# A change to a kernel

A Trainium2 kernel in raw Bass. Each change is traced through the code before it is run; then its result is given, and at the end why.

## The inputs

From the reference program:

~~~python
kernel_name = 'mk_gnn_ffn_d1_gnn_r8_7c9049'
~~~

The reference program's inputs, by name, type and shape:

~~~text
x: float32 [1250, 512]
src: int32 [20000]
dst: int32 [20000]
L0_gnn_W_self: float32 [512, 512]
L0_gnn_W_neigh: float32 [512, 512]
L0_gnn_bias: float32 [512]
L0_gnn_gamma: float32 [512]
L0_gnn_beta: float32 [512]
L0_ffn_router_w: float32 [64, 512]
L0_ffn_bias: float32 [64]
L0_ffn_shared_w_gate: float32 [2, 256, 512]
L0_ffn_shared_w_up: float32 [2, 256, 512]
L0_ffn_shared_w_down: float32 [2, 512, 256]
L0_ffn_w_gate: float32 [64, 256, 512]
L0_ffn_w_up: float32 [64, 256, 512]
L0_ffn_w_down: float32 [64, 512, 256]
~~~

## The kernel

This version passes the check below. Parts that the changes do not touch are left out, as marked.

~~~python
from contextlib import ExitStack
# ... lines 2 to 7 stand in the diff
U32 = mybir.dt.uint32
ALU = mybir.AluOpType
ACT = mybir.ActivationFunctionType
AX = mybir.AxisListType
P = 128
N, D, E, F = 1250, 512, 64, 256
TOPK = 6
SH = 2
CAP = N * TOPK * 2 // E
NT = -(-N // P)
NPAD = NT * P
LAST = N - (NT - 1) * P
DC, FC = D // P, F // P
EPS = 1e-5
EDGES, EP = 20000, 125
ET = EDGES // EP
EH = ET // 2
G = 8
NG = ET // G
DEG = NPAD - 1
# ... lines 28 to 37 stand in the diff
    def mark(self, ins):
        ins.then_inc(self.sem, 1)
        self.n += 1
    def wait(self):
        self.eng.wait_ge(self.sem, self.n)
# ... lines 43 to 47 left out
def gnn_moe(nc, x, src, dst, w_self, w_neigh, bias, gamma, beta, router_w, router_b,
            shared_gu, shared_down, expert_w, out):
    ctx = ExitStack()
    with ctx:
        def sb(name, shape, dt):
# ... lines 53 to 74 stand in the diff
        gamma_b = sb("gamma_b", [P, D], F32)
        beta_b = sb("beta_b", [P, D], F32)
        xn = sb("xn", [P, NT, D], F32)
# ... lines 78 to 82 left out
        wint = sb("wint", [1, 2, NG], I32)
# ... lines 84 to 91 stand in the diff
        counts = sb("counts", [P, NT, CW], F32)
# ... lines 93 to 98 left out
        xw = sb("xw", [P, D], F32)
# ... lines 100 to 104 left out
        def place_over(words):
            taken[0] += words
            assert taken[0] <= G * NPAD
# ... lines 108 to 114 stand in the diff
        tw_t = place_over(D).rearrange("p (c m) -> p c m", c=DC)
        ct = place_over(NT * P).rearrange("p (q m) -> p q m", q=NT)
        cw = place_over(NPAD)
        st1 = sb("st1", [P, 16], F32)
        st2 = sb("st2", [P, 16], F32)
        t_t = sb("t_t", [P, NT, D], F32)
        logits = sb("logits", [P, NT, E], F32)
# ... lines 122 to 125 left out
        v8 = sb("v8", [P, NT, 8], F32)
        lgw = sb("lgw", [P, E], F32)
# ... lines 128 to 133 stand in the diff
        mask = sb("mask", [P, E], BF16)
        msum = sb("msum", [P, E], BF16)
        slot = sb("slot", [P, TOPK], F32)
        keep = sb("keep", [P, TOPK], F32)
# ... lines 138 to 150 stand in the diff
        tokidx = sb("tokidx", [P, 2 * E], I32)
        cnt = sb("cnt", [1, E], F32)
        rank_f = sb("rank_f", [1, U + E], F32)
        rank = sb("rank", [1, U + E], I32)
# ... lines 155 to 170 stand in the diff
        s_cst = sem("consts_set")
# ... lines 172 to 175 left out
        s_past = {n: sem(f"past_{n}") for n in ("dve", "pe", "sp", "pool", "act")}
# ... lines 177 to 191 left out
        s_t, s_tst = sem("t_ready"), sem("t_stored")
        s_tT, s_tTc, s_lg, s_lgc = sem("t_T"), sem("t_T_copied"), sem("logits_done"), sem("logits_copied")
        s_tk = sem("t_T_kept")
        s_tt2 = sem("t_T_staged")
# ... lines 196 to 225 stand in the diff
            sp.dma_start(dst_i[:, :, :], dst.rearrange("(h t p) -> t h p", h=2, p=EP)).then_inc(s_dst, 16)
            sp.dma_start(src_i[:, :, :], src.rearrange("(h t p) -> t h p", h=2, p=EP)).then_inc(s_src, 16)
            sp.dma_start(xs[:, 0:NT - 1, :], x[0:(NT - 1) * P, :].rearrange("(t p) d -> p t d", p=P)).then_inc(s_x, 16)
            sp.wait_ge(s_xpad, 1)
            sp.dma_start(xs[0:LAST, NT - 1, :], x[(NT - 1) * P:N, :]).then_inc(s_x, 16)
            sp.dma_start(ws[:, :, :], w_self).then_inc(s_w, 16)
            sp.dma_start(wn[:, :, :], w_neigh).then_inc(s_wn, 16)
            sp.dma_start(rw[:, :, :], router_w).then_inc(s_rw, 16)
            for buf, vec in ((bias_b, bias), (gamma_b, gamma), (beta_b, beta), (rb, router_b)):
# ... lines 235 to 282 stand in the diff
            g.memset(xs[96:P, NT - 1, :], 0.0).then_inc(s_xpad, 1)
            pool.wait_ge(s_xpad, 1)
            g.memset(ident[:, :], 0.0).then_inc(s_idt, 1)
            g.memset(before[:, :], 1.0).then_inc(s_idt, 1)
# ... lines 287 to 291 left out
            g.iota(iota_h[:, :], [[1, CW]], base=0, channel_multiplier=0,
                   allow_small_or_imprecise_dtypes=True).then_inc(s_cst, 1)
# ... lines 294 to 296 left out
            for b in range(2):
                g.memset(hot_src[b][:, :, DEG:NPAD], 1.0).then_inc(s_hot0, 1)
            g.memset(counts[:, :, :], 0.0).then_inc(s_cc, 1)
            g.iota(iota_e[:, :], [[1, E]], base=0, channel_multiplier=0,
# ... lines 301 to 306 stand in the diff
            g.memset(zrow1[:, :], 0.0).then_inc(s_cst, 1)
            g.memset(rank_f[:, :], 0.0).then_inc(s_cst, 1)
            g.memset(zrows[:, :], 0.0).then_inc(s_z, 1)
            pool.wait_ge(s_xn, 1)
            g.tensor_copy(xw[:, :], xn[:, 0, :]).then_inc(s_xw, 1)
            with pool.Fori(1, NT) as w:
                pool.wait_ge(s_xT, w)
                g.tensor_copy(xw[:, :], xn[:, bass.ds(w, 1), :].rearrange("p a n -> p (a n)")).then_inc(s_xw, 1)
            with pool.Fori(0, NT) as w:
                pool.wait_ge(s_tTc, w + 1)
# ... lines 317 to 322 stand in the diff
                g.tensor_copy(idxb[h][s][:, :], tokidx[:, bass.ds(2 * e + h, 1)]).then_inc(e_idx, 1)
                pool.wait_ge(e_idx, 1)
# ... lines 325 to 357 stand in the diff
            pe.wait_ge(s_cst, 1)
# ... lines 359 to 478 left out
            def up_(w, par):
                if not isinstance(w, int) or w:
                    pe.wait_ge(s_hm, w)
# ... lines 482 to 488 stand in the diff
                gate_(w, par)
                if not first:
# ... lines 491 to 502 left out
            T.matmul(ps[:, 5, 0:P], zero_h[:, :], zero_h[:, :], start=False, stop=True,
                     skip_group_check=True).then_inc(s_tab, 1)
            pe.wait_ge(s_mask, NT + 1)
            T.matmul(ps[0:1, 6, 0:E], ones[:, 0:1], msum[:, :], start=True, stop=True).then_inc(s_cnt, 1)
            hidden_T(NT - 1)
            down(NT - 1)
# ... lines 509 to 548 stand in the diff
                r = [None, None] + r
                if first:
# ... lines 551 to 577 stand in the diff
            expert_body(E // U - 1, last=True)
        @block.scalar
        def _(act):
            A = nc.scalar
            def later(w):
                return not isinstance(w, int) or w > 0
            def flat(a):
                return a.rearrange("p a n -> p (a n)")
# ... lines 586 to 625 left out
            with act.Fori(1, NP) as k:
                roots(2 * k - 2)
                roots(2 * k - 1)
                neigh(k, 0)
# ... lines 630 to 635 stand in the diff
                    act.wait_ge(s_up, w - 1)
                A.activation(flat(tt2[par][:, :, :]), flat(t_t[:, bass.ds(w, 1), :]), ACT.Copy).then_inc(s_tt2, 1)
# ... lines 638 to 656 left out
            with act.Fori(1, NT // 2) as i:
                for par in range(2):
                    stage(2 * i + par, par)
# ... lines 660 to 704 stand in the diff
        def _(dve):
            V = nc.vector
            own = Steps(dve, dv)
            def later(w):
                return not isinstance(w, int) or w > 0
            def flat(a):
                return a.rearrange("p a n -> p (a n)")
# ... lines 712 to 730 left out
            own.mark(V.tensor_single_scalar(wint[:, 0, :], wint[:, 0, :], 7, ALU.arith_shift_right))
# ... lines 732 to 738 stand in the diff
            own.wait()
# ... lines 740 to 835 left out
            def tile(w):
# ... lines 837 to 853 left out
                V.tensor_scalar(tw[:, :], xrow, st2[:, 6:7], st2[:, 10:11], ALU.subtract, ALU.mult).then_inc(s_t, 1)
            def router(w):
                dve.wait_ge(s_tT, w + 1)
                if later(w):
# ... lines 858 to 884 stand in the diff
                own.wait()
                if later(w):
# ... lines 887 to 891 left out
            def place(w):
                ok = valid[:, bass.ds(w, 1)]
# ... lines 894 to 902 left out
                own.mark(V.scalar_tensor_tensor(out=lo[:, :], in0=half[:, :], scalar=float(-P), in1=slot[:, :],
                                                op0=ALU.mult, op1=ALU.add))
# ... lines 905 to 925 stand in the diff
# ... lines 926 to 928 left out
            def hidden(w):
# ... lines 930 to 933 left out
                V.tensor_tensor(hsh[:, :], ps[:, 1, :], sg[:, :], ALU.mult).then_inc(s_hm, 1)
            def base_row(w):
                xrow = flat(xs[:, bass.ds(w, 1), :])
# ... lines 937 to 942 stand in the diff
            own.restart()
            with dve.Fori(1, NT) as w:
# ... lines 945 to 950 left out
            own.mark(V.tensor_tensor(msum[:, :], msum[:, :], mask[:, :], ALU.add))
# ... lines 952 to 1038 stand in the diff
    import numpy as np
    import concourse.bacc as bacc
    from concourse.bass_utils import run_bass_kernel_spmd
    def chunks(a):
# ... lines 1043 to 1045 left out
    def rows(a):
        a = np.asarray(a)
        return a.reshape(-1, a.shape[-1]).T
    gu = np.concatenate([np.asarray(L0_ffn_w_gate), np.asarray(L0_ffn_w_up)], axis=1)
    gu = gu.transpose(0, 2, 1).reshape(E, DC, P, 2 * F).transpose(0, 2, 1, 3).reshape(E, P, DC * 2 * F)
    dn = np.asarray(L0_ffn_w_down).transpose(0, 2, 1).reshape(E, FC, P, D).transpose(0, 2, 1, 3).reshape(E, P, FC * D)
    sdn = np.asarray(L0_ffn_shared_w_down).transpose(0, 2, 1).reshape(SH * F, D)
    arrays = {
        "x": x, "src": src, "dst": dst,
        "w_self": chunks(t(L0_gnn_W_self)), "w_neigh": chunks(t(L0_gnn_W_neigh)),
        "bias": L0_gnn_bias, "gamma": L0_gnn_gamma, "beta": L0_gnn_beta,
        "router_w": chunks(t(L0_ffn_router_w)), "router_b": L0_ffn_bias,
        "shared_gu": chunks(np.concatenate([rows(L0_ffn_shared_w_gate), rows(L0_ffn_shared_w_up)], axis=1)),
# ... lines 1059 to 1063 left out
    for name in arrays:
        arrays[name] = np.ascontiguousarray(arrays[name])
        a = arrays[name]
# ... lines 1067 to 1070 stand in the diff
~~~

## The check

Each version is built for the chip and then run in the instruction-level simulator with its race detector on. The run must end, and the outputs must be finite and agree with the reference within bounds. A version can fail by a data race, a semaphore race, a deadlock, NaN or inf, wrong values, a read of memory that it has not written, or a refusal by the build. The simulator fills memory that was never written with NaN and refuses most reads of bytes that still belong to an earlier tile. The race detector takes semaphore waits and drains, with what follows from them, as order. Queue order serves between TensorE's matmuls and transposes, except in the row-tile case below; on another engine it does not order a compute instruction's write after an earlier compute instruction's read, whatever the distance. It also counts as data races, when nothing orders them, two engines on one PSUM bank and 32-partition quadrant, reads included; two matmuls from different row tiles of one tiling mode into one bank and quadrant; and two Pool instructions in which different Q7 cores both read or both write the same 16 partitions, the cores being counted from each operand's start partition. A wait on an engine's compute instruction covers its earlier compute instructions. Most reads of SBUF or PSUM bytes last written under another tensor's name are refused, padding included.

## Change 1, to the kernel above

~~~diff
--- before.py
+++ after.py
@@ -2,6 +2,7 @@
 import concourse.bass as bass
 from concourse import mybir
 F32 = mybir.dt.float32
+F32R = mybir.dt.float32r
 BF16 = mybir.dt.bfloat16
 F16 = mybir.dt.float16
 I32 = mybir.dt.int32
@@ -28,10 +29,12 @@
 CW = -(-(N + P) // 4) * 4
 NP = NT // 2
 assert NG == 2 * NT
-SLOTS = 2 * P
-ZROW = E * SLOTS
+TW = D + E
+ROWS = N + P
 U = 4
-WCOL = DC * 2 * F + FC * D
+WG = DC * 2 * F
+WCOL = WG + FC * D
+EARLY_REST = (G * NPAD + 2 * DC * D + NT * D) - (4 * WCOL + 8 * DC * P + 4 * FC * P + 4 * F)
 class Steps:
     def __init__(self, eng, sem):
         self.eng, self.sem, self.n = eng, sem, 0
@@ -53,22 +56,35 @@
             return ctx.enter_context(nc.sbuf_tensor(name, shape, dt))
         def sem(name):
             return ctx.enter_context(nc.semaphore(name))
-        t_dram = nc.dram_tensor("t_rows", [NPAD, D], F32).ap()
-        y_dram = nc.dram_tensor("y_rows", [ZROW + P, D], F32).ap()
+        t_dram = nc.dram_tensor("t_rows", [ROWS, TW], F32).ap()
         ps = ctx.enter_context(nc.psum_tensor("ps", [P, 8, 512], F32))
         acc = [ps[:, 3 * b:3 * b + 3, :].rearrange("p b n -> p (b n)") for b in range(2)]
+        with ExitStack() as early:
+            def sb_early(name, shape, dt):
+                return early.enter_context(nc.sbuf_tensor(name, shape, dt))
+            hot_all = sb_early("hot_all", [P, 2, G, NPAD], BF16)
+            ws = sb_early("ws", [P, DC, D], F32)
+            wn = sb_early("wn", [P, DC, D], F32)
+            xs = sb_early("xs", [P, NT, D], F32)
+        hot_src = [hot_all[0:EP, b, :, :] for b in range(2)]
+        w_hi = [sb(f"w_hi{b}", [P, WCOL], F32R) for b in range(2)]
+        w_lo = [sb(f"w_lo{b}", [P, WCOL], F32R) for b in range(2)]
+        xt = [[[sb(f"xt_{part}{h}_{b}", [P, DC, P], F32R) for b in range(2)] for h in range(2)] for part in ("hi", "lo")]
+        ht = [[sb(f"ht_{part}{h}", [P, FC, P], F32R) for h in range(2)] for part in ("hi", "lo")]
+        sil = [sb(f"sil{h}", [P, F], F32) for h in range(2)]
+        hh = [sb(f"hh{h}", [P, F], F32) for h in range(2)]
+        sb("early_rest", [P, EARLY_REST], F32)
         iota_h = sb("iota_h", [P, CW], F16)
         iota_e = sb("iota_e", [P, E], F32)
         ident = sb("ident", [P, P], F32)
         before = sb("before", [P, P], BF16)
         ones = sb("ones", [P, P], BF16)
         zero_h = sb("zero_h", [P, P], F16)
-        zrows = sb("zrows", [P, D], F32)
+        zrows = sb("zrows", [P, TW], F32)
         tok_f = sb("tok_f", [P, NT], F32)
+        tok1_f = sb("tok1_f", [P, NT], F32)
+        dump_f = sb("dump_f", [P, 1], F32)
         valid = sb("valid", [P, NT], F32)
-        xs = sb("xs", [P, NT, D], F32)
-        ws = sb("ws", [P, DC, D], F32)
-        wn = sb("wn", [P, DC, D], F32)
         rw = sb("rw", [P, DC, E], F32)
         rb = sb("rb", [P, E], F32)
         bias_b = sb("bias_b", [P, D], F32)
@@ -84,8 +100,6 @@
         wtab_f = sb("wtab_f", [1, 3, NG], F32)
         zrow1 = sb("zrow1", [1, E], F32)
         wtab = sb("wtab", [1, 3, NG], I32)
-        hot_all = sb("hot_all", [P, 2, G, NPAD], BF16)
-        hot_src = [hot_all[0:EP, b, :, :] for b in range(2)]
         hot_dst = [sb(f"hot_dst{b}", [EP, G, P], BF16) for b in range(2)]
         hot_more = sb("hot_more", [EP, G, P], BF16)
         dist = sb("dist", [EP, G, P], BF16)
@@ -108,7 +122,7 @@
             return over[:, taken[0] - words:taken[0]]
         wsg = place_over(DC * 2 * D).rearrange("p (c n) -> p c n", c=DC)
         nsum_t = place_over(DC * 2 * P).rearrange("p (c m) -> p c m", c=DC)
-        hn = place_over(D)
+        empty = place_over(2 * E)
         h0 = place_over(D)
         h1 = place_over(D)
         tw = place_over(D)
@@ -128,6 +142,7 @@
         v8w = sb("v8w", [P, 8], F32)
         i8 = sb("i8", [P, 8], U32)
         i6 = sb("i6", [P, TOPK], F32)
+        i6_all = sb("i6_all", [P, NT, TOPK], F32)
         ctf = ct[:, :, :].rearrange("p a n -> p (a n)")
         hot_e = ctf[:, 0:TOPK * E].rearrange("p (k e) -> p k e", k=TOPK)
         hot_s = ctf[:, TOPK * E:2 * TOPK * E].rearrange("p (k e) -> p k e", k=TOPK)
@@ -138,13 +153,11 @@
         half = sb("half", [P, TOPK], F32)
         lo = sb("lo", [P, TOPK], F32)
         hi = sb("hi", [P, TOPK], F32)
-        yrow = sb("yrow", [P, TOPK], F32)
-        yidx = sb("yidx", [P, NT, TOPK], I32)
         vm1 = sb("vm1", [P, NT], F32)
         ex6 = sb("ex6", [P, NT, TOPK], F32)
         zsum = sb("zsum", [P, 2, NT], F32)
         rden = sb("rden", [P, NT], F32)
-        gate = sb("gate", [P, NT, TOPK], F32)
+        gates = sb("gates", [P, NT, E], F32)
         hot_w = TOPK * P // 2
         hot_lo, hot_hi = (cw[:, q * hot_w:(q + 1) * hot_w].bitcast(F16).rearrange("p (k m) -> p k m", k=TOPK)
                           for q in range(2))
@@ -155,16 +168,9 @@
         cflat = counts[:, :, :].rearrange("p w n -> p (w n)")
         wbuf = [cflat[:, s * WCOL:(s + 1) * WCOL] for s in range(U)]
         idxb = [[sb(f"idx{h}_{s}", [P, 1], I32) for s in range(U)] for h in range(2)]
-        gx = [[xn[:, U * h + s, :] for s in range(U)] for h in range(2)]
-        xt = [ct[:, DC * h:DC * h + DC, :] for h in range(2)]
-        sil = [cw[:, F * h:F * h + F] for h in range(2)]
-        ht = [cw[:, F * (2 + h):F * (3 + h)].rearrange("p (c m) -> p c m", c=FC) for h in range(2)]
-        hh = [xw[:, F * h:F * h + F] for h in range(2)]
-        yb = [[t_t[:, U * h + s, :] for s in range(U)] for h in range(2)]
-        yg = [[xn[:, k, :] for k in range(TOPK)], None]
-        yg[1] = [t_t[:, k, :] for k in range(TOPK)]
-        cidx = [[sb(f"cidx{b}_{k}", [P, 1], I32) for k in range(TOPK)] for b in range(2)]
-        oacc = [tw, hn]
+        xflat = xn[:, :, :].rearrange("p w n -> p (w n)")
+        gx = [[xflat[:, (U * h + s) * TW:(U * h + s + 1) * TW] for s in range(U)] for h in range(2)]
+        yb = [[t_t[:, 2 * h + b, :] for b in range(2)] for h in range(2)]
         s_src, s_dst, s_x, s_w, s_wn, s_vec, s_rw = (sem(n) for n in (
             "src_in", "dst_in", "x_in", "w_self_in", "w_neigh_in", "vectors_in", "router_in"))
         s_gu, s_dn = sem("shared_gu_in"), sem("shared_down_in")
@@ -196,30 +202,29 @@
         s_ga, s_up, s_silu, s_hm = sem("gate_done"), sem("up_done"), sem("silu_done"), sem("hidden_done")
         s_hT, s_hTc, s_dw, s_base = sem("hidden_T"), sem("hidden_T_copied"), sem("down_done"), sem("base_ready")
         s_mask, s_pre = sem("mask_ready"), sem("prefix_done")
-        s_sub, s_exp = sem("logits_lowered"), sem("exps_done")
+        s_exp, s_gate, s_gst = sem("exps_done"), sem("gates_ready"), sem("gates_stored")
         s_z = sem("zrows_set")
-        s_zf = sem("second_rows_zeroed")
+        s_rest = sem("spare_rows_zeroed")
+        s_bst = sem("base_stored")
         s_hl, s_tab, s_cnt = sem("table_hot"), sem("table_added"), sem("tokens_counted")
         s_rank, s_tok = sem("rank_known"), sem("tokens_listed")
         e_w = [sem(f"expert_w_in{s}") for s in range(U)]
+        e_wh, e_wl = sem("weights_high"), sem("weights_low")
         e_idx = sem("expert_idx_copied")
         e_gx = [sem(f"rows_in{s}") for s in range(U)]
         e_gx2 = sem("second_rows_in")
         e_xT = sem("rows_T"), sem("second_rows_T")
-        e_xTc = sem("rows_T_copied"), sem("second_rows_T_copied")
+        e_xh = sem("rows_T_high"), sem("second_rows_T_high")
+        e_xl = sem("rows_T_low"), sem("second_rows_T_low")
         e_gu = sem("gate_up"), sem("second_gate_up")
         e_si = sem("silu"), sem("second_silu")
         e_h = sem("hidden"), sem("second_hidden")
         e_hT = sem("hid_T"), sem("second_hid_T")
-        e_hTc = sem("hid_T_copied"), sem("second_hid_T_copied")
+        e_hh = sem("hid_T_high"), sem("second_hid_T_high")
+        e_hl = sem("hid_T_low"), sem("second_hid_T_low")
         e_y = sem("y"), sem("second_y")
-        e_yc = sem("y_copied"), sem("second_y_copied")
-        e_st = [sem(f"y_stored{s}") for s in range(U)]
-        e_st2 = sem("zero_and_second_y_stored")
-        s_out = [sem(f"out_stored{b}") for b in range(2)]
-        c_idx = sem("combine_idx_copied")
-        c_y = [[sem(f"y_in{b}_{k}") for k in range(TOPK)] for b in range(2)]
-        c_acc = sem("combined")
+        e_yc = sem("y_scaled"), sem("second_y_scaled")
+        e_sc = sem("y_added")
         block = ctx.enter_context(nc.Block())
         @block.sync
         def _(sp):
@@ -235,48 +240,31 @@
                 v = vec.rearrange("(a n) -> a n", a=1)
                 sp.dma_start(buf[:, :], v.broadcast_to([P, v.shape[1]])).then_inc(s_vec, 16)
             sp.wait_ge(s_z, 1)
-            sp.dma_start(y_dram[ZROW:ZROW + P, :], zrows[:, :]).then_inc(e_st2, 16)
-            halves = y_dram[0:ZROW, :].rearrange("(e h p) d -> p h e d", h=2, p=P)
-            for q in range(4):
-                sp.dma_start(halves[:, 1, q * E // 4:(q + 1) * E // 4, :],
-                             zrows[:, :].rearrange("p (a d) -> p a d", a=1).broadcast_to([P, E // 4, D])).then_inc(s_zf, 16)
+            sp.dma_start(t_dram[NPAD:ROWS, :], zrows[0:ROWS - NPAD, :]).then_inc(s_rest, 16)
+            sp.dma_start(out[NPAD:ROWS, :], zrows[0:ROWS - NPAD, 0:D]).then_inc(s_rest, 16)
             sp.wait_ge(s_cc, NG + 1)
             sp.dma_start(wsg[:, :, :], shared_gu).then_inc(s_gu, 16)
             sp.wait_ge(s_self, NT)
             sp.dma_start(wsd[:, :, :], shared_down).then_inc(s_dn, 16)
             with sp.Fori(0, NT) as w:
                 sp.wait_ge(s_t, w + 1)
-                sp.dma_start(t_dram[bass.ds(w * P, P), :], tw).then_inc(s_tst, 16)
+                sp.dma_start(t_dram[bass.ds(w * P, P), 0:D], tw).then_inc(s_tst, 16)
             sp.wait_ge(s_ns, 2 * NP)
             for s in range(U):
                 sp.dma_start(wbuf[s], expert_w[s]).then_inc(e_w[s], 16)
-            def expert_io(i, load):
+            sp.wait_ge(s_gate, 1)
+            sp.dma_start(t_dram[0:NPAD, D:TW].rearrange("(w p) e -> p w e", p=P), gates[:, :, :]).then_inc(s_gst, 16)
+            with sp.Fori(0, NT) as w:
+                sp.wait_ge(s_base, w + 1)
+                sp.dma_start(out[bass.ds(w * P, P), :], xs[:, bass.ds(w, 1), :].rearrange("p a n -> p (a n)")).then_inc(s_bst, 16)
+            with sp.Fori(0, E // U - 1) as i:
                 for s in range(U):
-                    e = i * U + s
-                    r0 = sp.value_load(rank[0:1, bass.ds(e + U - 1, 1)], min_val=0, max_val=E)
-                    r1 = sp.value_load(rank[0:1, bass.ds(e + U, 1)], min_val=0, max_val=E)
-                    sp.wait_ge(e_yc[0], e + 2)
-                    sp.dma_start(y_dram[bass.ds(e * SLOTS, P), :], yb[0][s]).then_inc(e_st[s], 16)
-                    with sp.If(r1 > r0):
-                        sp.wait_ge(e_yc[1], r1 + 1)
-                        sp.dma_start(y_dram[bass.ds(e * SLOTS + P, P), :], yb[1][s]).then_inc(e_st2, 16)
-                    if load:
-                        sp.dma_start(wbuf[s], expert_w[bass.ds(e + U, 1), :, :].rearrange("a p n -> (a p) n")
-                                     ).then_inc(e_w[s], 16)
-                    with sp.If(r1 > r0):
-                        sp.wait_ge(e_st2, r1 * 16 + 16)
-                        sp.sem_inc(s_past["sp"], 1)
-            sp.wait_ge(s_rank, 1)
-            sp.wait_ge(s_zf, 64)
-            with sp.Fori(0, E // U - 1) as i:
-                expert_io(i, True)
-            expert_io(E // U - 1, False)
-            for w in range(NT):
-                sp.wait_ge(c_acc, (w + 1))
-                rows = P if w < NT - 1 else LAST
-                sp.dma_start(out[w * P:w * P + rows, :], oacc[w % 2][0:rows, :]).then_inc(s_out[w % 2], 16)
-            for b in range(2):
-                sp.wait_ge(s_out[b], 16 * (NT // 2))
+                    sp.wait_ge(e_wl, 2 * (i * U + s) + 2)
+                    sp.dma_start(wbuf[s], expert_w[bass.ds((i + 1) * U + s, 1), :, :].rearrange("a p n -> (a p) n")
+                                 ).then_inc(e_w[s], 16)
+            second = sp.value_load(rank[0:1, U + E - 1:U + E], min_val=0, max_val=E)
+            sp.wait_ge(e_sc, 16 * E + second * 16)
+            sp.sem_inc(s_past["sp"], 1)
         @block.gpsimd
         def _(pool):
             g = nc.gpsimd
@@ -301,6 +289,10 @@
                    allow_small_or_imprecise_dtypes=True).then_inc(s_cst, 1)
             g.iota(tok_f[:, :], [[P, NT]], base=0, channel_multiplier=1,
                    allow_small_or_imprecise_dtypes=True).then_inc(s_cst, 1)
+            g.iota(tok1_f[:, :], [[P, NT]], base=1, channel_multiplier=1,
+                   allow_small_or_imprecise_dtypes=True).then_inc(s_cst, 1)
+            g.iota(dump_f[:, :], [[1, 1]], base=N + 1, channel_multiplier=1,
+                   allow_small_or_imprecise_dtypes=True).then_inc(s_cst, 1)
             g.memset(ones[:, :], 1.0).then_inc(s_cst, 1)
             g.memset(zero_h[:, :], 0.0).then_inc(s_cst, 1)
             g.memset(msum[:, :], 0.0).then_inc(s_cst, 1)
@@ -317,6 +309,8 @@
                 g.tensor_copy(t_t[:, bass.ds(w, 1), :].rearrange("p a n -> p (a n)"),
                               tw_t.rearrange("p c m -> p (c m)")).then_inc(s_tk, 1)
             pool.wait_ge(s_tst, 16 * NT)
+            pool.wait_ge(s_gst, 16)
+            pool.wait_ge(s_rest, 32)
             pool.wait_ge(s_tok, 1)
             pool.wait_ge(s_rank, 1)
             def gather(e, s, h, done):
@@ -325,33 +319,40 @@
                 pool.sem_inc(e_idx, -1)
                 g.indirect_dma_start(gx[h][s], None, t_dram, bass.IndirectOffsetOnAxis(ap=idxb[h][s][:, :], axis=0)
                                      ).then_inc(done, 16)
-            with pool.Fori(0, E // U) as i:
+            def gather_both(e, s, r0, r1):
+                gather(e, s, 0, e_gx[s])
+                with pool.If(r1 > r0):
+                    with pool.If(r0 > 0):
+                        pool.wait_ge(e_gx2, r0 * 16)
+                        pool.sem_inc(s_past["pool"], 1)
+                    gather(e, s, 1, e_gx2)
+            def add(h, s, count):
+                if count is not None:
+                    pool.wait_ge(e_sc, count * 16)
+                pool.sem_inc(s_past["pool"], 1)
+                g.indirect_dma_start(out, bass.IndirectOffsetOnAxis(ap=idxb[h][s][:, :], axis=0), yb[h][s % 2], None,
+                                     compute_op=ALU.add).then_inc(e_sc, 16)
+            def add_both(e, s, r0, r1):
+                pool.wait_ge(e_yc[0], e + 2)
+                add(0, s, None if isinstance(e, int) and e == 0 else e + r0)
+                with pool.If(r1 > r0):
+                    pool.wait_ge(e_yc[1], r1 + 1)
+                    add(1, s, e + 1 + r0)
+            def expert_body(i, first=False):
+                r = [pool.value_load(rank[0:1, bass.ds(i * U + j, 1)], min_val=0, max_val=E) for j in range(2 * U)]
                 for s in range(U):
-                    e = i * U + s
-                    pool.wait_ge(e_xT[0], e + 1)
-                    gather(e, s, 0, e_gx[s])
-                    ro = pool.value_load(rank[0:1, bass.ds(e, 1)], min_val=0, max_val=E)
-                    r0 = pool.value_load(rank[0:1, bass.ds(e + U - 1, 1)], min_val=0, max_val=E)
-                    r1 = pool.value_load(rank[0:1, bass.ds(e + U, 1)], min_val=0, max_val=E)
-                    with pool.If(r1 > r0):
-                        pool.wait_ge(e_xT[1], ro + 1)
-                        gather(e, s, 1, e_gx2)
-                        pool.wait_ge(e_gx2, r1 * 16)
+                    gather_both(i * U + s, s, r[U + s - 1], r[U + s])
+                    if first and s == U - 1:
+                        pool.wait_ge(s_bst, 16 * NT)
                         pool.sem_inc(s_past["pool"], 1)
-            for s in range(U):
-                pool.wait_ge(e_st[s], 16 * (E // U))
-            second = pool.value_load(rank[0:1, U + E - 1:U + E], min_val=0, max_val=E)
-            pool.wait_ge(e_st2, second * 16 + 16)
-            pool.sem_inc(s_past["pool"], 1)
-            for w in range(NT):
-                b = w % 2
-                for k in range(TOPK):
-                    if w >= 2:
-                        pool.wait_ge(c_acc, w - 1)
-                    g.tensor_copy(cidx[b][k][:, :], yidx[:, w, k:k + 1]).then_inc(c_idx, 1)
-                    pool.wait_ge(c_idx, w * TOPK + k + 1)
-                    g.indirect_dma_start(yg[b][k], None, y_dram, bass.IndirectOffsetOnAxis(ap=cidx[b][k][:, :], axis=0)
-                                         ).then_inc(c_y[b][k], 16)
+                    if s == U - 1 or not first:
+                        add_both(i * U + s - U + 1, (s + 1) % U, r[s], r[s + 1])
+            expert_body(0, first=True)
+            with pool.Fori(1, E // U) as i:
+                expert_body(i)
+            r = [pool.value_load(rank[0:1, U + E - U + j:U + E - U + j + 1], min_val=0, max_val=E) for j in range(U)]
+            for s in range(1, U):
+                add_both(E - U + s, s, r[s - 1], r[s])
         @block.tensor
         def _(pe):
             T = nc.tensor
@@ -482,7 +483,7 @@
                 project(1, tt2[par], wsg[:, :, D:2 * D], s_up)
             pe.wait_ge(s_gu, 16)
             pe.wait_ge(s_dn, 16)
-            pe.wait_ge(s_cst, 10)
+            pe.wait_ge(s_cst, 12)
             pe.wait_ge(s_lgc, NT)
             T.matmul(ps[:, 5, 0:P], zero_h[:, :], zero_h[:, :], start=True, stop=False, skip_group_check=True)
             def shared(w, par, first=False):
@@ -509,40 +510,45 @@
             pe.wait_ge(s_base, NT)
             pe.wait_ge(s_tok, 1)
             pe.wait_ge(s_rank, 1)
-            pe.sem_inc(e_xT[0], U)
-            pe.sem_inc(e_xT[1], 1)
+            for h in range(2):
+                for q in (e_gu, e_hT, e_y):
+                    pe.sem_inc(q[h], 1)
             def rows_T(h, s, n):
-                pe.wait_ge(e_xTc[h], n)
+                pe.wait_ge(e_xl[h], n)
                 for c in range(DC):
                     m = T.transpose(ps[:, 4 * h, c * P:(c + 1) * P], gx[h][s][:, c * P:(c + 1) * P], ident[:, :])
                 m.then_inc(e_xT[h], 1)
+            def three_passes(bank, a, b, chunks, column):
+                for c in range(chunks):
+                    for p, (i, j) in enumerate(((0, 0), (0, 1), (1, 0))):
+                        m = T.matmul(ps[:, bank, :], a[i][:, c, :], b[j][:, column + c * D:column + (c + 1) * D],
+                                     start=(c == 0 and p == 0), stop=(c == chunks - 1 and p == 2))
+                return m
             def gate_up(h, s, n):
-                pe.wait_ge(e_xTc[h], n + 1)
+                pe.wait_ge(e_xl[h], n + 1)
                 pe.wait_ge(e_h[h], n)
-                for c in range(DC):
-                    m = T.matmul(ps[:, 4 * h + 1, :], xt[h][:, c, :], wbuf[s][:, c * 2 * F:(c + 1) * 2 * F],
-                                 start=(c == 0), stop=(c == DC - 1))
-                m.then_inc(e_gu[h], 1)
+                three_passes(4 * h + 1, [x[h][s % 2] for x in xt], [w_hi[s % 2], w_lo[s % 2]], DC, 0).then_inc(e_gu[h], 1)
             def hid_T(h, n):
                 pe.wait_ge(e_h[h], n + 1)
-                pe.wait_ge(e_hTc[h], n)
+                pe.wait_ge(e_hl[h], n)
                 for c in range(FC):
                     m = T.transpose(ps[:, 4 * h + 2, c * P:(c + 1) * P], hh[h][:, c * P:(c + 1) * P], ident[:, :])
                 m.then_inc(e_hT[h], 1)
             def down_y(h, s, n):
-                pe.wait_ge(e_hTc[h], n + 1)
+                pe.wait_ge(e_hl[h], n + 1)
                 pe.wait_ge(e_yc[h], n)
-                o = DC * 2 * F
-                for c in range(FC):
-                    m = T.matmul(ps[:, 4 * h + 3, :], ht[h][:, c, :], wbuf[s][:, o + c * D:o + (c + 1) * D],
-                                 start=(c == 0), stop=(c == FC - 1))
-                m.then_inc(e_y[h], 1)
+                three_passes(4 * h + 3, [x[h] for x in ht], [w_hi[s % 2], w_lo[s % 2]], FC, WG).then_inc(e_y[h], 1)
             def rows_T_both(e, s, turn_no, r0, r1):
                 pe.wait_ge(e_gx[s], turn_no * 16)
                 rows_T(0, s, e + 1)
                 with pe.If(r1 > r0):
                     pe.wait_ge(e_gx2, r1 * 16)
                     rows_T(1, s, r1)
+            def down_both(e, s, r0, r1):
+                pe.wait_ge(e_wl, 2 * e + 2)
+                down_y(0, s, e + 1)
+                with pe.If(r1 > r0):
+                    down_y(1, s, r1)
             def expert_body(i, first=False, last=False):
                 r = [pe.value_load(rank[0:1, bass.ds(i * U + j, 1)], min_val=0, max_val=E)
                      for j in range(2, U + (U if last else U + 1))]
@@ -551,27 +557,19 @@
                     rows_T_both(0, 0, 1, r[U - 1], r[U])
                 for s in range(U):
                     e = i * U + s
-                    pe.wait_ge(e_w[s], (i + 1) * 16)
+                    if not (last and s == U - 1):
+                        rows_T_both(e + 1, (s + 1) % U, i + 1 + (s + 1) // U, r[U + s], r[U + s + 1])
+                    pe.wait_ge(e_wl, 2 * e + 1)
                     gate_up(0, s, e + 1)
                     with pe.If(r[U + s] > r[U + s - 1]):
                         gate_up(1, s, r[U + s])
                     if not (first and s == 0):
-                        hid_T(0, e)
-                        with pe.If(r[U + s - 1] > r[U + s - 2]):
-                            hid_T(1, r[U + s - 1])
-                    if not (last and s == U - 1):
-                        rows_T_both(e + 1, (s + 1) % U, i + 1 + (s + 1) // U, r[U + s], r[U + s + 1])
-                    if not (first and s == 0):
-                        down_y(0, (s - 1) % U, e)
-                        with pe.If(r[U + s - 1] > r[U + s - 2]):
-                            down_y(1, (s - 1) % U, r[U + s - 1])
+                        down_both(e - 1, (s - 1) % U, r[U + s - 2], r[U + s - 1])
+                    hid_T(0, e + 1)
+                    with pe.If(r[U + s] > r[U + s - 1]):
+                        hid_T(1, r[U + s])
                 if last:
-                    hid_T(0, E)
-                    with pe.If(r[2 * U - 1] > r[2 * U - 2]):
-                        hid_T(1, r[2 * U - 1])
-                    down_y(0, U - 1, E)
-                    with pe.If(r[2 * U - 1] > r[2 * U - 2]):
-                        down_y(1, U - 1, r[2 * U - 1])
+                    down_both(E - 1, U - 1, r[2 * U - 2], r[2 * U - 1])
             expert_body(0, first=True)
             with pe.Fori(1, E // U - 1) as i:
                 expert_body(i)
@@ -630,6 +628,9 @@
                 neigh(k, 1)
             roots(NT - 2)
             roots(NT - 1)
+            act.wait_ge(s_lgc, NT)
+            A.activation(flat(gates[:, :, :]), flat(logits[:, :, :]), ACT.Exp).then_inc(s_exp, 1)
+            A.activation(flat(ex6[:, :, :]), flat(ex6[:, :, :]), ACT.Exp).then_inc(s_exp, 1)
             def stage(w, par):
                 act.wait_ge(s_tk, w + 1)
                 if not isinstance(w, int) or w >= 2:
@@ -660,45 +661,77 @@
                     silu(2 * i + par)
                     hidden_T(2 * i + par - 1)
             hidden_T(NT - 1)
-            act.wait_ge(s_sub, 1)
-            A.activation(flat(logits[:, :, :]), flat(logits[:, :, :]), ACT.Exp).then_inc(s_exp, 1)
-            A.activation(flat(ex6[:, :, :]), flat(ex6[:, :, :]), ACT.Exp).then_inc(s_exp, 1)
+            act.wait_ge(s_dw, NT)
+            act.wait_ge(s_tab, NT + 1)
             act.wait_ge(s_rank, 1)
-            act.sem_inc(e_yc[0], 1)
-            act.sem_inc(e_yc[1], 1)
+            act.wait_ge(s_base, NT)
+            for h in range(2):
+                for q in (e_yc,):
+                    act.sem_inc(q[h], 1)
+            def w_high(e, s, n, lo, hi, used, r):
+                act.wait_ge(e_w[s], n * 16)
+                if r is not None:
+                    act.wait_ge(used[0], e)
+                    act.wait_ge(used[1], r + 1)
+                A.activation(w_hi[s % 2][:, lo:hi], wbuf[s][:, lo:hi], ACT.Copy).then_inc(e_wh, 1)
+            def x_high(h, s, n, gu):
+                act.wait_ge(e_xT[h], n)
+                act.wait_ge(e_gu[h], gu)
+                A.activation(flat(xt[0][h][s % 2][:, :, :]), ps[:, 4 * h, :], ACT.Copy).then_inc(e_xh[h], 1)
             def e_silu(h, n):
-                act.wait_ge(e_gu[h], n)
+                act.wait_ge(e_gu[h], n + 1)
                 act.wait_ge(e_h[h], n)
-                A.activation(sil[h], ps[:, 4 * h + 1, 0:F], ACT.Silu).then_inc(e_si[h], 1)
-            def y_copy(h, s, n):
+                A.activation(sil[h][:, :], ps[:, 4 * h + 1, 0:F], ACT.Silu).then_inc(e_si[h], 1)
+            def h_high(h, n):
+                act.wait_ge(e_hT[h], n + 1)
                 act.wait_ge(e_y[h], n)
-                A.activation(yb[h][s], ps[:, 4 * h + 3, :], ACT.Copy).then_inc(e_yc[h], 1)
-            def y_both(e, s, turn_no, r):
-                if later(turn_no):
-                    act.wait_ge(e_st[s], turn_no * 16)
-                y_copy(0, s, e + 1)
-                with act.If(r[2] > r[1]):
-                    act.wait_ge(e_st2, r[0] * 16 + 16)
-                    y_copy(1, s, r[2])
+                A.activation(flat(ht[0][h][:, :, :]), ps[:, 4 * h + 2, 0:F], ACT.Copy).then_inc(e_hh[h], 1)
+            def y_scaled(h, e, s, n):
+                act.wait_ge(e_y[h], n + 1)
+                A.activation(yb[h][s % 2], ps[:, 4 * h + 3, :], ACT.Copy, scale=gx[h][s][:, bass.ds(D + e, 1)]
+                             ).then_inc(e_yc[h], 1)
+            def y_both(e, s, added, r0, r1):
+                if added:
+                    act.wait_ge(e_sc, (e - 1 + added[0]) * 16)
+                y_scaled(0, e, s, e + 1)
+                with act.If(r1 > r0):
+                    if added:
+                        act.wait_ge(e_sc, (e - 1 + added[1]) * 16)
+                    y_scaled(1, e, s, r1)
             def expert_body(i, first=False, last=False):
-                r = [act.value_load(rank[0:1, bass.ds(i * U + j, 1)], min_val=0, max_val=E) for j in range(2 * U)]
+                r = [act.value_load(rank[0:1, bass.ds(i * U + j, 1)], min_val=0, max_val=E)
+                     for j in range(0, U + (U if last else U + 1))]
                 if first:
-                    before_first = None
-                else:
-                    before_first = act.value_load(rank[0:1, bass.ds(i * U - 1, 1)], min_val=0, max_val=E)
-                r = [before_first] + r
+                    act.wait_ge(s_bst, 16 * NT)
+                    w_high(0, 0, 1, 0, WG, e_gu, None)
+                    w_high(0, 0, 1, WG, WCOL, e_y, None)
+                    x_high(0, 0, 1, 1)
+                    with act.If(r[U] > r[U - 1]):
+                        x_high(1, 0, r[U], r[U - 1] + 1)
                 for s in range(U):
                     e = i * U + s
+                    s1 = (s + 1) % U
+                    before = None if first and s == 0 else r[U + s - 1]
+                    if not (last and s == U - 1):
+                        x_high(0, s1, e + 2, e + 1)
+                        with act.If(r[U + s + 1] > r[U + s]):
+                            x_high(1, s1, r[U + s + 1], r[U + s - 1] + 1)
+                        w_high(e + 1, s1, i + 1 + (s + 1) // U, 0, WG, e_gu, before)
                     e_silu(0, e + 1)
-                    with act.If(r[U + s + 1] > r[U + s]):
-                        e_silu(1, r[U + s + 1])
+                    with act.If(r[U + s] > r[U + s - 1]):
+                        e_silu(1, r[U + s])
                     if not (first and s == 0):
-                        y_both(e - 1, (s - 1) % U, (i if s else i - 1), (r[s], r[U + s - 1], r[U + s]))
+                        y_both(e - 1, (s - 1) % U, None if first and s <= 2 else (r[U + s - 4], r[U + s - 3]),
+                               r[U + s - 2], r[U + s - 1])
+                    h_high(0, e + 1)
+                    with act.If(r[U + s] > r[U + s - 1]):
+                        h_high(1, r[U + s])
+                    if not (last and s == U - 1):
+                        w_high(e + 1, s1, i + 1 + (s + 1) // U, WG, WCOL, e_y, before)
                 if last:
-                    y_both(E - 1, U - 1, i, (r[U], r[2 * U - 1], r[2 * U]))
+                    y_both(E - 1, U - 1, (r[2 * U - 4], r[2 * U - 3]), r[2 * U - 2], r[2 * U - 1])
             expert_body(0, first=True)
-            expert_body(1)
-            with act.Fori(2, E // U - 1) as i:
+            with act.Fori(1, E // U - 1) as i:
                 expert_body(i)
             expert_body(E // U - 1, last=True)
         @block.vector
@@ -732,7 +765,7 @@
             own.wait()
             own.mark(V.tensor_copy(wtab_f[:, 1, :], wint[:, 0, :]))
             own.wait()
-            dve.wait_ge(s_cst, 10)
+            dve.wait_ge(s_cst, 12)
             own.mark(V.tensor_tensor_scan(wtab_f[:, 2, :], zrow1[:, 0:NG], wtab_f[:, 1, :], 0.0, ALU.add, ALU.add))
             own.wait()
             own.mark(V.tensor_tensor(wtab_f[:, 2, :], wtab_f[:, 2, :], wtab_f[:, 1, :], ALU.subtract))
@@ -858,27 +891,24 @@
                     dve.wait_ge(s_tk, w)
                 V.tensor_copy(flat(tw_t[:, :, :]), ps[:, 3, :]).then_inc(s_tTc, 1)
                 dve.wait_ge(s_lg, w + 1)
-                V.tensor_tensor(flat(logits[:, bass.ds(w, 1), :]), ps[:, 4, 0:E], rb[:, :], ALU.add).then_inc(s_lgc, 1)
+                own.mark(V.tensor_tensor(lgw[:, :], ps[:, 4, 0:E], rb[:, :], ALU.add))
+                own.wait()
+                own.mark(V.max(v8w[:, :], lgw[:, :]))
+                own.wait()
+                own.mark(V.max_index(i8[:, :], v8w[:, :], lgw[:, :]))
+                own.mark(V.tensor_scalar(flat(ex6[:, bass.ds(w, 1), :]), v8w[:, 0:TOPK], v8w[:, 0:1], None, ALU.subtract))
+                own.mark(V.tensor_scalar(flat(logits[:, bass.ds(w, 1), :]), lgw[:, :], v8w[:, 0:1], None, ALU.subtract))
+                own.wait()
+                V.tensor_copy(flat(i6_all[:, bass.ds(w, 1), :]), i8[:, 0:TOPK]).then_inc(s_lgc, 1)
+                dve.wait_ge(s_lgc, w + 1)
             own.restart()
             with dve.Fori(0, NT) as w:
                 tile(w)
                 router(w)
                 own.restart()
             def choose(w):
-                lg = flat(logits[:, bass.ds(w, 1), :])
-                v = flat(v8[:, bass.ds(w, 1), :])
                 ok, okm = valid[:, bass.ds(w, 1)], vm1[:, bass.ds(w, 1)]
-                dve.wait_ge(s_lgc, w + 1)
-                own.mark(V.tensor_copy(lgw[:, :], lg))
-                own.wait()
-                own.mark(V.max(v8w[:, :], lgw[:, :]))
-                own.wait()
-                own.mark(V.max_index(i8[:, :], v8w[:, :], lgw[:, :]))
-                own.mark(V.tensor_copy(v, v8w[:, :]))
-                own.wait()
-                own.mark(V.tensor_copy(i6[:, :], i8[:, 0:TOPK]))
-                own.wait()
-                own.mark(V.tensor_scalar(i6[:, :], i6[:, :], ok, okm, ALU.mult, ALU.add))
+                own.mark(V.tensor_scalar(i6[:, :], flat(i6_all[:, bass.ds(w, 1), :]), ok, okm, ALU.mult, ALU.add))
                 own.wait()
                 own.mark(V.tensor_tensor(hot_e[:, :, :], iota_e[:, :].rearrange("p (a e) -> p a e", a=1).broadcast_to([P, TOPK, E]),
                                          i6[:, :].rearrange("p (k a) -> p k a", a=1).broadcast_to([P, TOPK, E]), ALU.is_equal))
@@ -905,21 +935,15 @@
                 own.mark(V.scalar_tensor_tensor(out=hi[:, :], in0=i6[:, :], scalar=2.0, in1=half[:, :],
                                                 op0=ALU.mult, op1=ALU.add))
                 own.wait()
-                own.mark(V.scalar_tensor_tensor(out=yrow[:, :], in0=hi[:, :], scalar=float(P), in1=lo[:, :],
-                                                op0=ALU.mult, op1=ALU.add))
-                own.wait()
-                own.mark(V.scalar_tensor_tensor(out=yrow[:, :], in0=yrow[:, :], scalar=float(-ZROW), in1=keep[:, :],
-                                                op0=ALU.add, op1=ALU.mult))
                 own.mark(V.scalar_tensor_tensor(out=hi[:, :], in0=hi[:, :], scalar=1.0, in1=keep[:, :],
                                                 op0=ALU.add, op1=ALU.mult))
                 own.wait()
-                own.mark(V.tensor_scalar(flat(yidx[:, bass.ds(w, 1), :]), yrow[:, :], float(ZROW), None, ALU.add))
                 own.mark(V.tensor_scalar(hi[:, :], hi[:, :], -1.0, None, ALU.add))
                 own.wait()
                 if later(w):
                     dve.wait_ge(s_tab, w)
                 for k in range(TOPK):
-                    own.mark(V.tensor_scalar(hot_lo[:, k, :], iota_h[:, 0:P], lo[:, k:k + 1], tok_f[:, bass.ds(w, 1)],
+                    own.mark(V.tensor_scalar(hot_lo[:, k, :], iota_h[:, 0:P], lo[:, k:k + 1], tok1_f[:, bass.ds(w, 1)],
                                              ALU.is_equal, ALU.mult))
                     m = V.tensor_scalar(hot_hi[:, k, :], iota_h[:, 0:P], hi[:, k:k + 1], None, ALU.is_equal)
                     if k < TOPK - 1:
@@ -937,6 +961,17 @@
                 dve.wait_ge(s_dw, w + 1)
                 V.scalar_tensor_tensor(out=xrow, in0=ps[:, 3, :], scalar=1.0 / SH, in1=xrow,
                                        op0=ALU.mult, op1=ALU.add).then_inc(s_base, 1)
+            dve.wait_ge(s_exp, 2)
+            own.mark(V.tensor_reduce(zsum[:, 0, :], gates[:, :, :], AX.X, ALU.add))
+            own.mark(V.tensor_reduce(zsum[:, 1, :], ex6[:, :, :], AX.X, ALU.add))
+            own.wait()
+            own.mark(V.scalar_tensor_tensor(out=rden[:, :], in0=zsum[:, 0, :], scalar=1e-9, in1=zsum[:, 1, :],
+                                            op0=ALU.mult, op1=ALU.add))
+            own.wait()
+            own.mark(V.reciprocal(rden[:, :], rden[:, :]))
+            own.wait()
+            V.tensor_tensor(gates[:, :, :], gates[:, :, :],
+                            rden[:, :].rearrange("p (w a) -> p w a", a=1).broadcast_to([P, NT, E]), ALU.mult).then_inc(s_gate, 1)
             choose(0)
             place(0)
             hidden(0)
@@ -952,87 +987,68 @@
             own.wait()
             dve.sem_inc(s_mask, 1)
             dve.wait_ge(s_tab, NT + 1)
-            V.tensor_copy(tokidx[:, :], ps[:, 5, 0:2 * E]).then_inc(s_tok, 1)
+            own.mark(V.tensor_scalar(empty[:, :], ps[:, 5, 0:2 * E], 0.0, dump_f[:, :], ALU.is_equal, ALU.mult))
+            own.wait()
+            V.scalar_tensor_tensor(out=tokidx[:, :], in0=ps[:, 5, 0:2 * E], scalar=-1.0, in1=empty[:, :],
+                                   op0=ALU.add, op1=ALU.add).then_inc(s_tok, 1)
             dve.wait_ge(s_cnt, 1)
             own.mark(V.tensor_scalar(cnt[:, :], ps[0:1, 6, 0:E], float(P), None, ALU.is_gt))
             own.wait()
             own.mark(V.tensor_tensor_scan(rank_f[:, U:U + E], zrow1[:, :], cnt[:, :], 0.0, ALU.add, ALU.add))
             own.wait()
             V.tensor_copy(rank[:, :], rank_f[:, :]).then_inc(s_rank, 1)
+            dve.wait_ge(s_rank, 1)
             base_row(NT - 1)
-            for q in (e_xTc, e_h, e_hTc):
+            for q in (e_xl, e_h, e_hl):
                 for h in range(2):
                     dve.sem_inc(q[h], 1)
-            top = v8[:, :, 0:1]
-            own.mark(V.tensor_tensor(logits[:, :, :], logits[:, :, :], top.broadcast_to([P, NT, E]), ALU.subtract))
-            V.tensor_tensor(ex6[:, :, :], v8[:, :, 0:TOPK], top.broadcast_to([P, NT, TOPK]), ALU.subtract).then_inc(s_sub, 1)
-            dve.wait_ge(s_exp, 2)
-            own.mark(V.tensor_reduce(zsum[:, 0, :], logits[:, :, :], AX.X, ALU.add))
-            own.mark(V.tensor_reduce(zsum[:, 1, :], ex6[:, :, :], AX.X, ALU.add))
-            own.wait()
-            own.mark(V.scalar_tensor_tensor(out=rden[:, :], in0=zsum[:, 0, :], scalar=1e-9, in1=zsum[:, 1, :],
-                                            op0=ALU.mult, op1=ALU.add))
-            own.wait()
-            own.mark(V.reciprocal(rden[:, :], rden[:, :]))
-            own.wait()
-            own.mark(V.tensor_tensor(gate[:, :, :], ex6[:, :, :],
-                                     rden[:, :].rearrange("p (w a) -> p w a", a=1).broadcast_to([P, NT, TOPK]), ALU.mult))
-            own.wait()
-            def rows_T(h, n):
-                dve.wait_ge(e_xT[h], n + (U if h == 0 else 1))
-                if h == 1 or later(n - 1):
-                    dve.wait_ge(e_h[h], n)
-                V.tensor_copy(flat(xt[h][:, :, :]), ps[:, 4 * h, :]).then_inc(e_xTc[h], 1)
+            def w_low(s, n, lo, hi):
+                dve.wait_ge(e_wh, n)
+                V.tensor_tensor(w_lo[s % 2][:, lo:hi], wbuf[s][:, lo:hi], w_hi[s % 2][:, lo:hi].bitcast(F32), ALU.subtract
+                                ).then_inc(e_wl, 1)
+            def x_low(h, s, n):
+                dve.wait_ge(e_xh[h], n)
+                V.tensor_tensor(flat(xt[1][h][s % 2][:, :, :]), ps[:, 4 * h, :], flat(xt[0][h][s % 2][:, :, :]).bitcast(F32),
+                                ALU.subtract).then_inc(e_xl[h], 1)
             def hid(h, n):
                 dve.wait_ge(e_si[h], n)
-                dve.wait_ge(e_hTc[h], n)
-                V.tensor_tensor(hh[h], ps[:, 4 * h + 1, F:2 * F], sil[h], ALU.mult).then_inc(e_h[h], 1)
-            def hid_T(h, n):
                 dve.wait_ge(e_hT[h], n)
-                dve.wait_ge(e_yc[h], n)
-                V.tensor_copy(flat(ht[h][:, :, :]), ps[:, 4 * h + 2, 0:F]).then_inc(e_hTc[h], 1)
+                V.tensor_tensor(hh[h][:, :], ps[:, 4 * h + 1, F:2 * F], sil[h][:, :], ALU.mult).then_inc(e_h[h], 1)
+            def h_low(h, n):
+                dve.wait_ge(e_hh[h], n)
+                V.tensor_tensor(flat(ht[1][h][:, :, :]), ps[:, 4 * h + 2, 0:F], flat(ht[0][h][:, :, :]).bitcast(F32),
+                                ALU.subtract).then_inc(e_hl[h], 1)
             def expert_body(i, first=False, last=False):
                 r = [dve.value_load(rank[0:1, bass.ds(i * U + j, 1)], min_val=0, max_val=E)
-                     for j in range(2, U + (U if last else U + 1))]
-                r = [None, None] + r
+                     for j in range(U - 1, U + (U if last else U + 1))]
+                r = [None] * (U - 1) + r
                 if first:
-                    rows_T(0, 1)
+                    w_low(0, 1, 0, WG)
+                    w_low(0, 2, WG, WCOL)
+                    x_low(0, 0, 1)
                     with dve.If(r[U] > r[U - 1]):
-                        rows_T(1, r[U])
+                        x_low(1, 0, r[U])
                 for s in range(U):
                     e = i * U + s
-                    if not (first and s == 0):
-                        hid_T(0, e)
-                        with dve.If(r[U + s - 1] > r[U + s - 2]):
-                            hid_T(1, r[U + s - 1])
+                    s1 = (s + 1) % U
+                    if not (last and s == U - 1):
+                        x_low(0, s1, e + 2)
+                        with dve.If(r[U + s + 1] > r[U + s]):
+                            x_low(1, s1, r[U + s + 1])
+                        w_low(s1, 2 * e + 3, 0, WG)
                     hid(0, e + 1)
                     with dve.If(r[U + s] > r[U + s - 1]):
                         hid(1, r[U + s])
+                    h_low(0, e + 1)
+                    with dve.If(r[U + s] > r[U + s - 1]):
+                        h_low(1, r[U + s])
                     if not (last and s == U - 1):
-                        rows_T(0, e + 2)
-                        with dve.If(r[U + s + 1] > r[U + s]):
-                            rows_T(1, r[U + s + 1])
-                if last:
-                    hid_T(0, E)
-                    with dve.If(r[2 * U - 1] > r[2 * U - 2]):
-                        hid_T(1, r[2 * U - 1])
+                        w_low(s1, 2 * e + 4, WG, WCOL)
             expert_body(0, first=True)
             with dve.Fori(1, E // U - 1) as i:
                 expert_body(i)
             expert_body(E // U - 1, last=True)
-            for w in range(NT):
-                b = w % 2
-                if w >= 2:
-                    dve.wait_ge(s_out[b], 16 * (w // 2))
-                for k in range(TOPK):
-                    dve.wait_ge(c_y[b][k], 16 * (w // 2 + 1))
-                    m = V.scalar_tensor_tensor(out=oacc[b][:, :], in0=yg[b][k], scalar=gate[:, w, k:k + 1],
-                                               in1=xs[:, w, :] if k == 0 else oacc[b][:, :], op0=ALU.mult, op1=ALU.add)
-                    if k < TOPK - 1:
-                        own.mark(m)
-                        own.wait()
-                m.then_inc(c_acc, 1)
-_OUT = ((N, D), "float32")
+_OUT = ((ROWS, D), "float32")
 def kernel(x, src, dst, L0_gnn_W_self, L0_gnn_W_neigh, L0_gnn_bias, L0_gnn_gamma, L0_gnn_beta, L0_ffn_router_w,
            L0_ffn_bias, L0_ffn_shared_w_gate, L0_ffn_shared_w_up, L0_ffn_shared_w_down, L0_ffn_w_gate, L0_ffn_w_up,
            L0_ffn_w_down):
@@ -1067,4 +1083,4 @@
         args.append(nc.dram_tensor(name, a.shape, mybir.dt.from_np(a.dtype), kind="ExternalInput").ap())
     args.append(nc.dram_tensor("out", _OUT[0], F32, kind="ExternalOutput").ap())
     gnn_moe(nc, *args)
-    return run_bass_kernel_spmd(nc, [arrays], core_ids=[0]).results[0]["out"]
+    return run_bass_kernel_spmd(nc, [arrays], core_ids=[0]).results[0]["out"][:N]
~~~

### Trace

1. The diff in order.
- F32R is added. TW=576, ROWS=1378, WG=2048, WCOL=3072, and EARLY_REST is new.
- t_dram widens to [1378, 576] and y_dram goes.
- `hot_all`, `ws`, `wn`, `xs` become early tensors. `w_hi`, `w_lo`, `xt`, `ht`, `sil`, `hh`, `early_rest` take the same bytes.
- `tok1_f`, `dump_f`, `i6_all`, `gates`, `empty` are new; `yidx`, `yrow`, `gate`, `hn`, `cidx` go.
- `gx` rows are 576 words in xn; `yb` has two buffers per half in t_t.
- Semaphores: `s_gate`, `s_gst`, `s_rest`, `s_bst`, `e_wh`, `e_wl`, `e_xh`, `e_xl`, `e_hh`, `e_hl`, `e_sc`.
- SP zeroes spare rows, stores gates and base rows, and reloads weights on `e_wl`.
- Pool gathers rows and scatters with add into `out`. The old `e_xT` waits before a gather go.
- PE does three F32R passes per product in banks 4h+1 and 4h+3.
- ACT makes the high parts, silu and scaled y. DVE makes the low parts, and its router work moves earlier.
- `out` has 1378 rows, cut to N on return.

2. Early region in words per partition. hot_all 2·8·1280 bf16 = 10240 words, ws 2048, wn 2048, xs 5120: 19456. Later tensors: 4·3072 = 12288, xt 8·512 = 4096, ht 4·256 = 1024, sil and hh 1024: 18432. The rest is 1024, which equals EARLY_REST, so the `sb("early_rest", ...)` line closes the region exactly and later names lie clear of xs.

3. Other sizes. `wbuf` needs 12288 of NT·CW = 10·1380 = 13800 words. `gx` needs 8·576 = 4608 of 5120. Both fit. `sb` totals otherwise change by small amounts or by removed tensors.

4. Indices. A filled slot holds token+1 (at most 1280, exact in fp16), and the final −1 restores it. An empty slot gives −1 + (1251+p) = 1250+p, at most 1377, inside ROWS. All indices in one scatter differ. Rows 1280..1377 of t_dram and out are zeroed under `s_rest`, which Pool waits for at 32. Rows 1250..1279 of out come from the base stores. No unwritten row is read.

5. Router. `logits` and `ex6` are now stored lowered by the maximum. ACT waits for `s_lgc` at NT and does both exps. DVE waits for `s_exp` at 2, and the sums and reciprocal are each followed by `own.wait()`. Gates cover all 64 experts, but only selected tokens reach an expert's list, so the scale column D+e is the right one.

6. Are the `e_sc` counts consistent? For expert e the first add waits for e + r0, the second for e + 1 + r0, so adds are serial. At ACT s=3 in the first body, y of expert 2 waits for 1 + r[3], which is the first add of expert 0, the last user of yb[0][0]. The last body uses r[2U−4], the seconds up to expert E−4, which matches. The yb reuse is closed by `act.wait_ge(e_sc, (e - 1 + added[0]) * 16)`.

7. Base rows against the adds. `if first and s == U - 1: pool.wait_ge(s_bst, 16 * NT)` stands before the first add, so accumulation follows the stores.

8. Reuse of `idxb` on Pool. First body: gathers for experts 0, 1, 2, 3, then `add_both(0, 0, ...)`. It issues `indirect_dma_start(out, IndirectOffsetOnAxis(ap=idxb[0][0]...), yb[0][0], None, ...)` with `then_inc(e_sc, 16)`. If expert 0 has no second half, nothing more is waited. Body i=1, s=0 begins with `gather_both(4, 0, ...)`, whose gather does `g.tensor_copy(idxb[0][0][:, :], tokidx[...])`. What orders this write after the scatter's read of idxb[0][0]? The preceding waits are `e_yc[0]` at 2, `s_bst`, and none on `e_sc`. The scatter of expert 0 is only waited for in `add(0, 1, 1 + r0)`, after gather 4. In a middle trip, e=21: the scatter of expert 17 (slot 1) is issued after gather 20, then gather 21 rewrites slot 1. The same holds at each trip. If a second half exists, `add(1, ...)` waits for the first add and covers idxb[0], but idxb[1] is then exposed only when the next user of that slot also has a second half.

9. Does queue order serve? The scatter is a DMA, complete only when its semaphore has the full increment, and the Trainium skill's DMA page says the ordering an author has is that completion semaphore. The tensor_copy is a Pool instruction issued behind it. The Pool queue does not order this copy's write after the scatter's read. The removed code held `pool.wait_ge(e_xT[0], e + 1)` before each gather, which ordered reuse after the earlier gather; the scatter is a new reader with no counterpart. The `idxb` access is unordered whenever an expert has at most 128 tokens; the mean is 1250·6/64, about 117, so such experts exist.

10. A second place: `tw`, in the overlay. Offsets from the printed `place_over` calls: wsg 0..4096, nsum_t ..5120, empty ..5248, h0 ..5760, h1 ..6272, tw 6272..6784. w_lo[0] spans 6144..9216, so tw lies in its columns 128..640, inside 0:WG. The start of `taken` is not printed, but the total is 9856 of 10240, so it shifts by at most 384. The last t row store, `sp.dma_start(t_dram[...], 0:D], tw).then_inc(s_tst, 16)`, reads tw; the printed wait for 160 is Pool's. DVE's `w_low(0, 1, 0, WG)` writes w_lo[0] after `e_wh` 1, which ACT raises after `s_dw`, `s_tab`, `s_rank`, `s_base`, `s_bst` and `e_w[0]`. Is `s_tst` = 160 implied? `s_bst` comes from later SP DMAs, whose completion says nothing of earlier ones: the same page states completion is not FIFO per issuing engine. The Pool chain enters through `e_gx` and `e_gx2`, which ACT meets at `x_high` and DVE at `x_low`, after these writes. No printed line closes it; `tile` is partly left out, though any wait there can only cover stores issued before tile 9.

11. Remaining places. For w_hi reuse, `act.wait_ge(used[0], e)` with the primed `e_gu` and `e_y` orders writes after PE's reads. PSUM: the bank 4h transpose waits for `e_xl[h]` n, and bank 4h+1 waits for `e_h`. hid_T(e) in bank 4h+2 waits for `e_hl`. DVE's x_low reads the bank after ACT's read through `e_xh`. These hold. PE meets gate_up(e) only after rows_T(e+1), and ACT's x_high(e+1) waits for `e_gu` at e+1, raised for expert e−1 given the primed count, so no cycle appears.

12. Weighing. The two findings are of one class: a DMA's read of SBUF overwritten without its completion semaphore. The tw overlay is met first in program time, and the idxb reuse follows at expert 4 and recurs. The arithmetic, indices and counts hold. The forecast is a data race.

Verdict before the run: it fails with a data race (chance of passing: 12 in 100).

### Result

The version failed with a data race.

~~~text
RaceCondition: Single-core race (core 0)
WRITE(idx0_0) without proper synchronization with prior op READ(idx0_0) that updates y_added to 16, but this WRITE only waited on y_added >= 0.
Prior Instruction I-439 :  PL DMACopy out=[dt.float32@out_set:[[512, 1378], [1, 512]]] in=[dt.float32@t_t_set:[[5120, 128], [1, 512]], dt.int32@idx0_0_set:[[1, 128], [1, 1]], R[Pool_last_index_437]] queue=qPoolDynamic mode=Copy oob_is_err=True cce_op=AluOpType.add single_packet=False ant_dge_precooked=False  update:S[y_added]+=16
Current Instruction I-581 :  PL TensorCopy out=[dt.int32@idx0_0_set:[[1, 128], [1, 1]]] in=[dt.int32@tokidx_set:R[Pool_tmp_586][[128, 128], [1, 1]]]  update:S[expert_idx_copied]++1
~~~

## Trying a fix

Steps 8 and 9 found it: I-439 is expert 0's scatter, reading `idx0_0` and raising `y_added` to 16; I-581 is expert 4's index copy, which waited for none of it. Step 10's unwaited last store from `tw` is mended too.

~~~diff
--- before.py
+++ after.py
@@ -342,4 +342,7 @@
                 r = [pool.value_load(rank[0:1, bass.ds(i * U + j, 1)], min_val=0, max_val=E) for j in range(2 * U)]
                 for s in range(U):
+                    if not first:
+                        pool.wait_ge(e_sc, (i * U + s - U + 1 + r[s]) * 16)
+                        pool.sem_inc(s_past["pool"], 1)
                     gather_both(i * U + s, s, r[U + s - 1], r[U + s])
                     if first and s == U - 1:
@@ -1024,4 +1027,5 @@
                 r = [None] * (U - 1) + r
                 if first:
+                    dve.wait_ge(s_tst, 16 * NT)
                     w_low(0, 1, 0, WG)
                     w_low(0, 2, WG, WCOL)
~~~

Before the gather of expert e, e−3 first adds and `r[s]` second adds have been issued, so the new count covers every scatter that read either index buffer of the slot. All of them are already issued, so no cycle arises. The `s_tst` wait holds back the overwrite of `tw` and depends on nothing later. What remains is a fault that the early stop hid, such as wrong values in the three-pass products or the tail. Chance of passing: 77 in 100.

The patched version passed the check.

The run confirms that waiting for the issued adds before a slot's refill cures the `idxb` race; it was not run on a chip. The price is the overlap of an expert's adds with the gather four experts later. The `s_tst` wait may be order not needed: "Step 10's unwaited last store" rests on partly left-out lines and on a claim about DMAs that is too broad. No further place shows in the printed lines.

## Why change 1 failed

The deciding rule is that Pool queue order does not order a compute instruction's write after an earlier DMA's read of the same bytes; the write must be ordered after that DMA's completion, by a wait or an explicit drain, or by what follows from them. Before the change `idxb` served only gathers, and `pool.wait_ge(e_xT[0], e + 1)`, primed by U, covered the gather of expert e − U.

Harm on a chip is unclear: the printed lines do not settle when a scatter reads its indices.

The trace in hindsight. The forecast was right, and steps 8 and 9 reached the reported pair, including the first collision at expert 4.

Step 12 counts the `tw` overlay as a finding met first in program time. Expert 0's add waits for its scaled y, so DVE's first `w_low` came before the reported copy, and the run named `idx0_0` all the same. That speaks against the overlay as a reported race.

Step 10 goes too far in saying of the later SP DMAs that their "completion says nothing of earlier ones". Within one queue of one DMA engine a later packet's write comes after an earlier packet's read, so the base stores under `s_bst` may order the read of `tw` where both DMAs use the same rings. Nothing orders it across engines, and part of `tile` is left out, so the overlay stays open. Its 6272..6784 against 6144..9216 recounts correctly, with the start of `taken` as the step allows.

The pass also agrees, in the simulator, with the space, index and count checks of steps 2 to 6 and with the no-cycle claim of step 11.

To carry over. When a change makes an asynchronous DMA a new, later reader of a buffer that is refilled, check that the refill is ordered after that DMA's completion, by waits or drains or what follows from them, on every path, including the one where conditional second halves are skipped.
